# A change to a kernel

A Trainium2 kernel in raw Bass for eight cores. Each change is traced through the code before it is run; then its result is given, and at the end why.

## The inputs

The reference program's inputs, by name, type and shape, before any split over the cores:

~~~text
x: float32 [128, 64, 256]
adj: float32 [64, 64]
L0_gnn_Wg0: float32 [256, 256]
L0_gnn_bg0: float32 [256]
L0_gnn_Wg1: float32 [256, 256]
L0_gnn_bg1: float32 [256]
L0_gnn_Wih: float32 [4, 1024, 256]
L0_gnn_Whh: float32 [4, 1024, 256]
L0_gnn_bih: float32 [4, 1024]
L0_gnn_bhh: float32 [4, 1024]
L1_gnn_W1: float32 [256, 512]
L1_gnn_W2: float32 [512, 1024]
L1_gnn_W3: float32 [1024, 256]
L2_gnn_W1: float32 [256, 128]
L2_gnn_b1: float32 [128]
L2_gnn_W2: float32 [128, 256]
L2_gnn_b2: float32 [256]
L3_gnn_W_lin: float32 [256, 256]
L3_gnn_W_val: float32 [256, 256]
L3_gnn_a: float32 [4, 64]
L3_gnn_W_out: float32 [256, 256]
L3_gnn_src: int32 [512]
L3_gnn_dst: int32 [512]
~~~

## The kernel

This version passes the check below. Parts that the changes do not touch are left out, as marked.

~~~python
from contextlib import ExitStack
import concourse.bass as bass
from concourse import mybir
ALU = mybir.AluOpType
ACT = mybir.ActivationFunctionType
F32 = mybir.dt.float32
BF16 = mybir.dt.bfloat16
F32R = mybir.dt.float32r
I32 = mybir.dt.int32
AX_X = mybir.AxisListType.X
CORES = 8
BATCH, T, D = 128 // CORES, 64, 256
P = 128
GB = BATCH
GT = GB * T
TILES = GT // P
HALF = TILES // 2
HN = HALF * P
EDGES = 512
HEADS = 4
CH = EDGES // P
ROWS = GB * HEADS
BANK = 512
# ... lines 24 to 26 left out
SECTIONS = 24
MID = T // 2
NARROWINGS = 3
# ... lines 30 to 41 stand in the diff
def col(ap):
    return ap.rearrange("p (n o) -> p n o", o=1)
def lstm_units():
# ... lines 45 to 51 left out
UNIT_AT = {u: n for n, u in enumerate(UNITS)}
FORGETS = [sum(1 for x in UNITS[:n] if x[2] > 0) for n in range(NU + 1)]
AX, H1, Y0, H2, RANK = 0, 2, 4, 6, 8
# ... lines 55 to 64 stand in the diff
S2U = ZZ + 1
W2U = S2U + 8
B2U = W2U + 1
# ... lines 68 to 71 left out
XWQU = XW1U + 2
HID = XWQU + 2
SEEDS = (H1, H1 + 1, H2, H2 + 1, X2, X2 + 1, HID)
SLOTS = 3
# ... lines 76 to 99 left out
class Semaphores:
    def __init__(self, ctx, nc):
        def sem(name):
            return ctx.enter_context(nc.semaphore(name))
# ... lines 104 to 107 left out
        self.lstm_in, self.w1_in = sem("lstm_weights_in"), sem("layer1_weights_in")
        self.centre_made, self.parts_sb, self.wa_sb = sem("centring_made"), sem("weighted_queries_sb"), sem("head_sums_sb")
        self.edges_in, self.w23_in = sem("edges_in"), sem("layers23_weights_in")
        self.made, self.blocks_made, self.bias_made = sem("iotas_made"), sem("blocks_made"), sem("lstm_bias_made")
# ... lines 112 to 116 left out
        self.filled, self.emptied = sem("psum_filled"), sem("psum_emptied")
# ... lines 118 to 120 left out
        self.pool_own = sem("pool_own")
        self.mean_sb, self.sq_sb, self.scale_sb = sem("mean_sb"), sem("squares_sb"), sem("scale_sb")
        self.norm_sb = [sem("first_half_normed"), sem("second_half_normed")]
# ... lines 124 to 134 left out
        N = T
# ... lines 136 to 146 left out
        self.YT = sb("b_yt", [P, 2, GT])
# ... lines 148 to 150 left out
        self.ecol = sb("b_ecol", [P, 2, CH])
# ... lines 152 to 173 left out
        N = T
        self.pidx_i, self.iota_i = sb("pidx_i", [P, P], I32), sb("iota_i", [P, P], I32)
        self.pidx, self.iota = sb("pidx", [P, P]), sb("iota", [P, P])
        self.ones = sb("ones", [N, P])
# ... lines 178 to 187 left out
def layers_0_1(nc, dram, keep):
    N = T
    with ExitStack() as ctx:
        def sb(name, shape, dt=F32):
            return ctx.enter_context(nc.sbuf_tensor(name, shape, dt))
        S = Semaphores(ctx, nc)
        ps = keep["ps"]
        ident, E, X, lstm_w = keep["ident"], keep["edges"], keep["X"], keep["lstm_w"]
        hh = Householder(sb)
        adj, adjT = sb("adj_sb", [N, N]), sb("adjT_sb", [P, N])
        bda, bdw = sb("bd_adjT", [P, P]), sb("bd_wT", [P, P])
# ... lines 199 to 219 left out
        WXT = lstm_w[:, 12288:14336].rearrange("p (c n) -> p c n", c=2)
# ... lines 221 to 225 left out
        sums, sumsq, nmean = (sb(n, [P, TILES]) for n in ("row_sums", "row_squares", "neg_mean"))
        var, rstd, shift = (sb(n, [P, TILES]) for n in ("row_var", "row_rstd", "row_shift"))
        tri = Tridiagonal(sb)
        E6, E7 = ps[:, 6, :], ps[:, 7, :]
        def banks(unit):
            b = 2 * (unit % SLOTS)
            return ps[:, b:b + 2, :]
# ... lines 233 to 237 left out
        def _(sp):
# ... lines 239 to 243 left out
            for h in range(2):
                quarter = slice(HALF * h, HALF * h + HALF // 2)
                sp.dma_start(X[:, quarter, :], x_rows[:, quarter, :]).then_inc(S.x_in[h], 16)
# ... lines 247 to 257 left out
            for tile, name in ((W1, "L1_W1"), (W2, "L1_W2"), (W3, "L1_W3")):
                sp.dma_start(tile[:, :, :], dram[name].rearrange(by_rows, p=P)).then_inc(S.w1_in, 16)
# ... lines 260 to 282 left out
        def _(pool):
            g = nc.gpsimd
            g.iota(hh.pidx_i[:, :], pattern=[[0, P]], base=0, channel_multiplier=1).then_inc(S.made, 1)
            g.iota(hh.iota_i[:, :], pattern=[[1, P]], base=0, channel_multiplier=0).then_inc(S.made, 1)
            g.memset(hh.mhalf_pow[:, :], -0.5).then_inc(S.made, 1)
            g.memset(hh.ones[:, :], 1.0).then_inc(S.made, 1)
# ... lines 289 to 291 left out
            g.iota(E.node_i[:, :], pattern=[[0, 1]], base=0, channel_multiplier=1).then_inc(S.made, 1)
            g.iota(E.col_i[:, :], pattern=[[0, 2], [1, N]], base=0, channel_multiplier=0).then_inc(S.made, 1)
            g.iota(E.pos_i[:, :], pattern=[[1, EDGES]], base=0, channel_multiplier=0).then_inc(S.made, 1)
            g.iota(E.key_i[:, :], pattern=[[P, CH]], base=0, channel_multiplier=1).then_inc(S.made, 1)
# ... lines 296 to 311 left out
            node, src_f, dst_f, ecol = E.node, E.src_f, E.dst_f, E.ecol
# ... lines 313 to 329 left out
            pool.wait_ge(S.emptied, RANK + 1)
# ... lines 331 to 353 left out
            g.tensor_scalar(CENTRE[:, 0, :], ident[:, :], -1.0 / D, None, ALU.add).then_inc(S.centre_made, 1)
            g.memset(CENTRE[:, 1, :], -1.0 / D).then_inc(S.centre_made, 1)
            def layer_norm(half_at, n):
                first, second = slice(0, HALF), slice(HALF, TILES)
                def mean(t, unit):
                    pool.wait_ge(S.emptied, unit + 1)
                    g.tensor_scalar(nmean[:, t], sums[:, t], -1.0 / D, None, ALU.mult).then_inc(S.mean_sb, 1)
                def root(t, k):
                    pool.wait_ge(S.sq_sb, k)
                    chain(g.tensor_scalar(var[:, t], sumsq[:, t], 1.0 / D, LN_EPS, ALU.mult, ALU.add))
                    chain(g.tensor_tensor(rstd[:, t], var[:, t], E.mhalf[:, :], ALU.pow))
# ... lines 365 to 367 left out
                    mean(second, half_at + 1)
                else:
                    mean(second, half_at + 1)
# ... lines 371 to 378 stand in the diff
                    pool.wait_ge(S.filled, XTU + 2)
                    for q in range(HALF, TILES):
                        g.tensor_scalar(X[:, q, :], X[:, q, :], nmean[:, q:q + 1], rstd[:, q:q + 1], ALU.add, ALU.mult)
            layer_norm(TOK, 0)
            pool.wait_ge(S.emptied, COLS + 1)
# ... lines 384 to 387 left out
            pool.wait_ge(S.emptied, AA + 1)
            g.tensor_tensor(E.ES[0:N, :], E.ES[0:N, :], E.SRC[0:N, :], ALU.mult).then_inc(S.z_in, 1)
            pool.wait_ge(S.emptied, WCU + 1)
# ... lines 391 to 402 left out
            pool.wait_ge(S.emptied, XW1U + 2)
            chain(g.tensor_tensor(E.XWa[:, :, :], E.XWa[:, :, :], col(rstd[:, :]).to_broadcast([P, TILES, HEADS]), ALU.mult))
        @block.tensor
        def _(pe):
            def eigen_matmuls():
# ... lines 408 to 423 left out
                nc.tensor.transpose(E7[0:N, 128:128 + P], hh.M[:, :], ident[:, :]).then_inc(S.tr_out, 1)
                yield SETUP_COLS
                for it in range(1 + NARROWINGS):
# ... lines 427 to 429 left out
                    if it == 0:
                        yield POINT_COLS
                        pe.wait_ge(S.points_in, 1)
                        mm(E7[:, 448:449], tri.left_of[:, :], tri.one[:, :], start=True, stop=True).then_inc(S.points_out, 1)
                    yield PASS_COLS[it] if it < NARROWINGS else LAST_COLS
                pe.wait_ge(S.tr_in, 2)
                mm(E7[0:N, 320:384], hh.ones[:, 0:N], hh.DG[:, :], start=True, stop=True).then_inc(S.tr_out, 1)
                yield FACTOR_COLS
                pe.wait_ge(S.tr_in, 3)
                mm(E7[:, 384:448], keep["bd_UT"][:, :], tri.QP[:, :], start=True, stop=True).then_inc(S.tr_out, 1)
                yield SWAP_COLS
                pe.wait_ge(S.tr_in, 4)
                mm(E7[0:N, 448:512], ident[:, N:P], tri.ZP[:, :], start=True, stop=True).then_inc(S.tr_out, 1)
                yield SIGN_COLS
                pe.wait_ge(S.tr_in, 5)
                mm(E7[0:N, 128:128 + P], tri.Zs[:, :], tri.pair_sum[0:N, :], start=True, stop=True).then_inc(S.tr_out, 1)
                yield OUT_COLS
                pe.wait_ge(S.tr_in, 6)
# ... lines 448 to 454 stand in the diff
                    n *= size
# ... lines 456 to 462 stand in the diff
                    return nc.tensor.matmul(out[:, part:n], lhsT, high, **flags)
                ins = nc.tensor.matmul(out, lhsT, rhs, **flags)
                left[0] -= n
# ... lines 466 to 471 stand in the diff
            def slot(unit):
                if unit >= SLOTS:
                    pe.wait_ge(S.emptied, unit - SLOTS + 1)
                return banks(unit)
            def open_for_seed(unit, opened=S.opened):
                any_16 = hh.ones[:, :].bitcast(BF16)
                for c in range(2):
# ... lines 479 to 484 stand in the diff
                        last = mm(out[:, c, t * P:(t + 1) * P], src[:, tok + t, chunk * P:(chunk + 1) * P], mat[:, :],
                                  start=first, stop=(first or t == HALF - 1))
                return last
# ... lines 488 to 490 left out
            nc.tensor.matmul(E6[:, 0:N], hh.ones[:, :], adjT[0:N, :], start=True, stop=True)\
                .then_inc(S.rowsum_ps, 1)
            pe.wait_ge(S.blocks_made, 1)
# ... lines 494 to 500 stand in the diff
            mix_nodes(slot(AX + 1), X, range(2), bda, True, HALF).then_inc(S.filled, 1)
            open_for_seed(H1 + 1)
            pe.wait_ge(S.w0_in, 32)
            for h in range(2):
                out = slot(H1 + h)
                pe.wait_ge(S.emptied, AX + h + 1)
                pe.wait_ge(S.seeded, h + 1)
                for oc in range(2):
                    for kc in range(2):
                        last = mm(out[:, oc, :], Wg0[:, kc, oc * P:(oc + 1) * P], AXT[:, kc, h * HN:(h + 1) * HN],
                                  start=False, stop=(kc == 1))
                last.then_inc(S.filled, 1)
            for h in range(2):
                out = slot(Y0 + h)
                pe.wait_ge(S.emptied, H1 + h + 1)
# ... lines 516 to 522 left out
            for h in range(2):
                out = slot(H2 + h)
                pe.wait_ge(S.emptied, Y0 + h + 1)
                pe.wait_ge(S.seeded, 2 + h + 1)
                last = mix_nodes(out, Y, range(2), bda, False, 4 * h)
                last.then_inc(S.filled, 1)
            out = slot(RANK)
            pe.wait_ge(S.smaller_sb, CH)
            for c in range(CH):
                for k in range(CH):
# ... lines 533 to 542 stand in the diff
                src = HT if p == 1 else HB
                gates = (0, 1, 3) if step == 0 else (0, 1, 2, 3)
                wide = {0: 0, 1: 2, 2: 1, 3: 3}
                def part(fc, weights, rhs, first, final):
# ... lines 547 to 553 left out
                if (p, step) == (MAX_SKIP, 0):
                    slot(LSTM + u + 1)
                    for half, done in enumerate((UNIT_AT[(3, 0, 2, 1)] + 1, windows_done(p, tile))):
                        pe.wait_ge(S.h_sb, done)
                        cols = slice(half * P, half * P + P)
# ... lines 559 to 569 left out
                if (p, tile) == (1, 2):
                    pe.wait_ge(S.emptied, H2 + 2)
                if step == 0 and windows_done(p, tile):
                    pe.wait_ge(S.h_sb, windows_done(p, tile))
                for fc in range(2):
                    slot(LSTM + u + fc)
                    last = part(fc, Wih[:, p - 1], lambda kc: windows(src, kc, p, tile, step), True, step == 0)
                    if step == 0:
                        last.then_inc(S.filled, 1)
                if step > 0:
                    pe.wait_ge(S.h_sb, UNIT_AT[(p, tile, step - 1, 1)] + 1)
# ... lines 581 to 587 stand in the diff
                    mm(out[:, j, :], ident[:, :], X[:, 4 * h + 2 * j:4 * h + 2 * j + 2, :], start=True, stop=False)
            pe.wait_ge(S.h_sb, NU)
            pe.wait_ge(S.kept_sb, 2)
            for h in range(2):
                out = banks(TOK + h)
                for j in range(2):
                    for t in range(2):
                        for fc in range(2):
                            tok = (4 * h + 2 * j + t) * P
                            last = mm(out[:, j, t * D + fc * P:t * D + (fc + 1) * P], HF[:, fc, tok:tok + P],
                                      ident[:, :], start=False, stop=(t == 1 and fc == 1))
                last.then_inc(S.filled, 1)
            out = slot(SORT)
            pe.wait_ge(S.place_sb, CH)
            for q in range(2):
                for c in range(CH):
# ... lines 604 to 623 stand in the diff
            for c in range(2):
                for at, w in ((0, slice(Q_AT, V_AT)), (D, slice(0, HIDDEN))):
                    for kc in range(2):
                        mm(out[:, c, at:at + w.stop - w.start], CENTRE[:, (kc + c) % 2, :], E.W[:, kc, w],
# ... lines 628 to 637 stand in the diff
                            last = mm(out[:, t, :], WXT[:, kc, tok:tok + P], W1[:, kc, :], start=(kc == 0),
                                      stop=(kc == 1))
                    last.then_inc(S.filled, 1)
            pe.wait_ge(S.dst_made, 1)
            mm(slot(AA)[0:N, 0, :], E.adjT[:, :], E.DST[0:N, :], start=True, stop=True).then_inc(S.filled, 1)
            for h in range(2):
                for j in range(2):
                    out = slot(WSU + 2 * h + j)
                    pe.wait_ge(S.emptied, S1U + 2 * h + 2)
                    mix_nodes(out, S1, range(2 * j, 2 * j + 2), bdw, True, 4 * h).then_inc(S.filled, 1)
            pe.wait_ge(S.z_in, 1)
            mm(slot(ZZ)[:, 0, :], hh.ones[:, :], E.ES[0:N, :], start=True, stop=True).then_inc(S.filled, 1)
            for h in range(2):
                for j in range(4):
                    out = slot(S2U + 4 * h + j)
                    pe.wait_ge(S.emptied, WSU + 2 * h + 2)
# ... lines 654 to 659 left out
            for unit, left_side in ((W2U, lambda kc: W2T[:, kc, :]),
                                    (B2U, lambda kc: E.b2_col[:, kc:kc + 1].to_broadcast([P, P]))):
                out = slot(unit)
                if unit == W2U:
                    pe.wait_ge(S.emptied, WCU + 1)
# ... lines 665 to 669 left out
            for h in range(2):
                out = slot(Y3 + h)
                pe.wait_ge(S.emptied, S2U + 4 * h + 4)
# ... lines 673 to 678 left out
            for h in range(2):
                out = slot(X2 + h)
                pe.wait_ge(S.emptied, Y3 + h + 1)
                pe.wait_ge(S.seeded, 4 + h + 1)
                for j in range(2):
                    t = 4 * h + 2 * j
                    last = mm(out[:, j, :], bdw[:, :], Y1[:, t:t + 2, :], start=False, stop=True)
                last.then_inc(S.filled, 1)
            for h in range(2):
                out = slot(XTU + h)
# ... lines 689 to 696 stand in the diff
                    last = mm(out, XT[:, kc, (4 * h + t) * P:(4 * h + t + 1) * P], w[:, kc, :], start=(kc == 0),
                              stop=(kc == 1))
                return last
            for h in range(2):
                out = slot(XW1U + h)
                pe.wait_ge(S.emptied, XTU + h + 1)
                for t in range(HALF):
# ... lines 704 to 706 left out
            for h in range(2):
                out = slot(XWQU + h)
                for t in range(HALF):
# ... lines 710 to 725 left out
        def _(act):
# ... lines 727 to 729 left out
            for h in range(2):
                quarter = slice(HALF * h + HALF // 2, HALF * h + HALF)
                act.dma_start(X[:, quarter, :], x_rows[:, quarter, :]).then_inc(S.x_in[h], 16)
# ... lines 733 to 735 left out
            def empty(unit, out, func):
                act.wait_ge(S.filled, unit + 1)
                a(out, banks(unit), func).then_inc(S.emptied, 1)
            def by_tiles(unit):
                return banks(unit).rearrange("p b (t n) -> p (b t) n", n=D)
            def norm_sums(unit, half):
# ... lines 742 to 745 left out
                last.then_inc(S.emptied, 1)
            def norm_squares(half):
                act.wait_ge(S.mean_sb, half + 1)
# ... lines 749 to 752 left out
            def norm_scale(half):
                act.wait_ge(S.scale_sb, half // 2 + 1)
                t0 = (half % 2) * HALF
                for t in range(t0, t0 + HALF):
                    last = a(X[:, t, :], X[:, t, :], ACT.Identity, bias=shift[:, t:t + 1], scale=rstd[:, t:t + 1])
                last.then_inc(S.norm_sb[1], 1)
# ... lines 759 to 770 left out
            a(rowsum[:, :], E6[:, 0:N], ACT.Copy).then_inc(S.rowsum_sb, 1)
# ... lines 772 to 784 left out
            for h in range(2):
                act.wait_ge(S.filled, H2 + h + 1)
                for nodes in (slice(0, T),) if h == 0 else (slice(0, MID), slice(MID, T)):
# ... lines 788 to 790 left out
                    last.then_inc(S.emptied if nodes.stop == T else S.first_nodes_sb, 1)
            act.wait_ge(S.filled, RANK + 1)
            a(E.rank[:, :], banks(RANK)[:, 0, 0:CH], ACT.Copy).then_inc(S.emptied, 1)
            act.wait_ge(S.bias_made, 1)
            for u, (p, tile, step, fc) in enumerate(UNITS):
# ... lines 796 to 806 left out
                gate(3, 3, ACT.Sigmoid).then_inc(S.emptied, 1)
                act.wait_ge(S.c_sb, u + 1)
                a(GATE[:, (LSTM + u) % SLOTS, 1, 0:n], C[:, tile % 2, fc, 0:n], ACT.Tanh).then_inc(S.tanh_sb, 1)
                if (p, step) == (MAX_SKIP, 1):
                    act.wait_ge(S.h_sb, windows_done(MAX_SKIP, 0))
                    a(HF[:, fc, :].rearrange("q (b w s) -> q b w s", w=T // MAX_SKIP, s=MAX_SKIP)[:, :, :, 0:MAX_SKIP - 1],
                      HB[:, fc, :].rearrange("q (w s b) -> q b w s", s=MAX_SKIP, b=GB)[:, :, :, 0:MAX_SKIP - 1],
                      ACT.Copy).then_inc(S.kept_sb, 1)
            norm_sums(TOK, 0)
# ... lines 816 to 832 stand in the diff
            act.wait_ge(S.filled, AA + 1)
            a(E.ES[0:N, :], banks(AA)[0:N, 0, :], ACT.Copy).then_inc(S.emptied, 1)
            for h in range(2):
                for j in range(2):
                    empty(WSU + 2 * h + j, WS[:, h, 2 * j:2 * j + 2, :], ACT.Copy)
            act.wait_ge(S.filled, ZZ + 1)
            a(E.LOGA[:, :], banks(ZZ)[:, 0, :], ACT.Ln, bias=E.eps[:, 0:1]).then_inc(S.emptied, 1)
            for h in range(2):
                for j in range(4):
                    empty(S2U + 4 * h + j, S2[:, h, 2 * j:2 * j + 2, :], ACT.Relu)
                if h == 0:
                    act.wait_ge(S.parts_sb, 1)
                    for c in range(2):
                        for head in range(HEADS):
                            d = slice(head * D // HEADS, (head + 1) * D // HEADS)
                            last = a(PARTS[:, c, d], PARTS[:, c, d], ACT.Copy, scale=0.2, accum_out=E.W[:, c, A_AT + head:A_AT + head + 1])
                    last.then_inc(S.wa_sb, 1)
# ... lines 850 to 856 stand in the diff
                if h == 0:
                    act.wait_ge(S.norm_sb[1], 1)
                    seed_residual(X2 + 1, 1)
            norm_sums(X2, 2)
            norm_sums(X2 + 1, 3)
            empty(XTU, XT[:, :, 0:HN], ACT.Copy)
            norm_squares(2)
            empty(XTU + 1, XT[:, :, HN:GT], ACT.Copy)
            norm_squares(3)
            def scaled(unit, out, h):
                act.wait_ge(S.filled, unit + 1)
                for t in range(HALF if h == 0 else HALF // 2):
                    last = a(out[:, 4 * h + t, :], by_tiles(unit)[:, t, :], ACT.Copy, scale=rstd[:, 4 * h + t:4 * h + t + 1])
# ... lines 870 to 876 stand in the diff
                for t in range(4 * h, 4 * h + 4):
                    at = t % 2 * Q_AT
                    a(XW1[:, t, :], banks(XW1U + h)[:, t % HALF // 2, at:at + HIDDEN], ACT.Copy, scale=rstd[:, t:t + 1])
                a(E.XWa[:, 4 * h:4 * h + 4, :].rearrange("p (b t) h -> p b t h", b=2),
                  banks(XW1U + h)[:, :, 0:2 * Q_AT].rearrange("p b (t n) -> p b t n", n=Q_AT)[:, :, :, A_AT:Q_AT],
                  ACT.Copy).then_inc(S.emptied, 1)
            scaled(XWQU, XWQ, 0).then_inc(S.emptied, 1)
            act.wait_ge(S.opened, SEEDS.index(HID) + 1)
            a(banks(HID).rearrange("p b (t n) -> p (b t) n", n=HIDDEN),
              E.b1[:, :].rearrange("p (o n) -> p o n", o=1).to_broadcast([P, TILES, HIDDEN]), ACT.Copy)
            scaled(XWQU + 1, XWQ, 1).then_inc(S.emptied, 1)
        @block.vector
        def _(dve):
# ... lines 890 to 897 left out
            def link(ins, wait=True):
                t = tick(ins)
                if wait:
                    after(t)
            M, V, U, R, sc, above = hh.M, hh.V, hh.U, hh.R, hh.sc, hh.above
            pidx, iota = hh.pidx, hh.iota
# ... lines 904 to 906 left out
            link(v.tensor_copy(pidx[:, :], hh.pidx_i[:, :]), wait=False)
# ... lines 908 to 923 left out
            last.then_inc(S.blocks_made, 1)
# ... lines 925 to 938 left out
            last.then_inc(S.blocks_made, 1)
# ... lines 940 to 954 left out
            def constants():
                for half in range(2):
                    r = slice(half * N, half * N + N)
                    yield tick(v.tensor_copy(tri.pair_sum[r, :].rearrange("p (b n) -> p b n", n=N),
                                             ident[r, r].rearrange("p (o n) -> p o n", o=1).to_broadcast([N, 2, N])))
# ... lines 960 to 965 left out
                yield tick(v.tensor_scalar(tri.steps[:, :], iota[:, 0:SECTIONS], 1.0, None, ALU.add))
                yield tick(v.scalar_tensor_tensor(tri.all_steps[:, :], tri.lane[:, :].to_broadcast([P, SECTIONS]),
                                                  float(SECTIONS), tri.steps[:, :], ALU.mult, ALU.add))
                yield tick(v.tensor_tensor(tri.right[:, :], iota[0:N, 0:N], pidx[0:N, 0:N], ALU.subtract))
                yield tick(v.tensor_scalar(tri.right[:, :], tri.right[:, :], -1.0, None, ALU.is_equal))
            made = constants()
# ... lines 972 to 983 stand in the diff
def reflect(nc, dve, S, hh, ident, E7, row_and_x, tick, after, k):
    N = T
    v = nc.vector
# ... lines 987 to 989 left out
    mx, xrow = E7[:, 0:N], E7[:, N:2 * N]
    alpha = xrow[:, first:at]
    guess, root2, root4, vcol, tu = (E7[:, q:q + 1] for q in range(REFLECT_AT, REFLECT_AT + 5))
    U = E7[:, REFLECT_AT + N:REFLECT_AT + 2 * N]
    one_hot = E7[:, REFLECT_AT + 2 * N + first:REFLECT_AT + 2 * N + at]
# ... lines 995 to 1055 left out
class Tridiagonal:
    def __init__(self, sb):
        N = T
# ... lines 1059 to 1066 left out
        self.lam, self.steps, self.rc, self.cnt = (sb(n, [P, SECTIONS]) for n in ("lam", "steps", "rc", "cnt"))
        self.all_steps = sb("all_steps", [P, SECTIONS])
        self.st = sb("st", [P, 64])
        place = sb("points_then_pivots", [P, 16 * N])
        self.found = place[:, 0:N * SECTIONS // 2].rearrange("p (n s) -> p n s", n=N)
# ... lines 1072 to 1075 left out
                               for q in range(2))
        self.QP6, self.product = (place[0:N, 13 * N + 6 * q:13 * N + 6 * q + 6] for q in range(2))
        self.Z, self.Zs = sb("Z", [N, N]), sb("Zs", [N, N])
# ... lines 1079 to 1085 stand in the diff
    pair_sum, shifted, pivot, halves = tri.pair_sum, tri.shifted, tri.pivot, tri.halves
    lam, steps, rc, cnt, lane = tri.lam, tri.steps, tri.rc, tri.cnt, tri.lane[:, :]
    st_lanes = tri.st
# ... lines 1089 to 1092 left out
    v.tensor_tensor(hh.DG[:, :], hh.M[0:N, :], ident[0:N, 0:N], ALU.mult).then_inc(S.tr_in, 1)
    dve.wait_ge(S.tr_out, 1)
    tick(v.tensor_copy(E_all[:, 0:N - 1], E7[:, 2 * N - 2:N - 1:-1]))
    t_e = tick(v.tensor_copy(E_all[:, N - 1:N], E7[:, 2 * N - 1:2 * N]))
    t_d = tick(v.tensor_copy(D_[:, ::-1], E7[:, 0:N]))
# ... lines 1098 to 1130 left out
    def count(it, places):
# ... lines 1132 to 1152 left out
        t_inv = tick(v.reciprocal(rc[N:P, :], pivot[N:P, end, :]))
# ... lines 1154 to 1157 left out
        link(v.tensor_scalar(halves[N:P, 0, :], rc[N:P, :], nE2_end[N:P, MID - 1:MID], None, ALU.mult))
        v.tensor_scalar(halves[:, 0, :], halves[:, 0, :], 1e30, -1e30, ALU.min, ALU.max).then_inc(S.halves_in, 1)
        dve.wait_ge(S.halves_out, it + 1)
    def narrow(left):
        link(v.scalar_tensor_tensor(st[:, 0:1], left, st[:, 4:5], st[:, 0:1], ALU.mult, ALU.add), wait=False)
        link(v.tensor_scalar(st[:, 4:5], st[:, 4:5], 1.0 / (SECTIONS + 1), None, ALU.mult))
# ... lines 1164 to 1176 stand in the diff
    narrow(E7[:, 448:449])
    for it in range(1, 1 + NARROWINGS):
        count(it, steps)
        link(v.tensor_scalar(rc[:, :], meeting, 0.0, tri.lane_less[:, :], ALU.is_ge, ALU.add))
        link(v.tensor_tensor(cnt[:, :], under, rc[:, :], ALU.is_le))
        link(v.tensor_reduce(st[:, 5:6], cnt[:, :], AX_X, ALU.add))
        narrow(st[:, 5:6])
    lamc = st[:, 6:7]
    link(v.scalar_tensor_tensor(lamc, st[:, 4:5], 0.5 * (SECTIONS + 1), st[:, 0:1], ALU.mult, ALU.add))
    v.tensor_scalar(hh.DG[:, :], ident[0:N, 0:N], lamc[0:N], None, ALU.mult).then_inc(S.tr_in, 1)
# ... lines 1187 to 1192 left out
        last = start + way * (size - 1)
# ... lines 1194 to 1250 left out
    link(v.tensor_tensor(swap[:, :], pair_sum[:, :], ident[:, :], ALU.subtract), wait=False)
# ... lines 1252 to 1260 left out
    link(v.tensor_copy(tri.ZP[:, K:N], dlt[:, K:N]), wait=False)
# ... lines 1262 to 1274 left out
    link(v.memset(swap[:, :], 0.0), wait=False)
    after(t_inv)
    t_root = tick(v.scalar_tensor_tensor(root, inv, n2, guess, ALU.mult, ALU.add))
    link(v.memset(keep["bd_U"][:, :], 0.0), wait=False)
# ... lines 1279 to 1338 left out
    link(v.scalar_tensor_tensor(high, d_high, k47, leaf, ALU.mult, ALU.add))
    link(v.tensor_tensor(d_inner, low, high, ALU.subtract))
    link(v.scalar_tensor_tensor(inner, d_inner, low_side[:, 1:2], high, ALU.mult, ALU.add))
# ... lines 1342 to 1349 stand in the diff
        r = slice(half * N, half * N + N)
        link(v.tensor_copy(bdu[r, r], E7[r, 0:N]), wait=False)
        link(v.tensor_copy(bdut[r, r], E7[r, N:2 * N]), wait=(half == 1))
PIECES = [(15, -1, 16, 15), (16, 1, 16, 15), (31, -1, 32, 31), (32, 1, 32, 31), (47, -1, 16, 47), (48, 1, 16, 47)]
def layers_2_3(nc, dram, keep):
    N = T
# ... lines 1356 to 1358 left out
    SLOTS = (0, 2, 6)
    BUFFERS = len(SLOTS)
    with ExitStack() as ctx:
        def sb(name, shape, dt=F32):
            return ctx.enter_context(nc.sbuf_tensor(name, shape, dt))
        def sem(name):
            return ctx.enter_context(nc.semaphore(name))
        ps = keep["ps"]
        ident, bdu, bdut, X, E = keep["ident"], keep["bd_U"], keep["bd_UT"], keep["X"], keep["edges"]
        W2, b2, W2c, b2c, Wout, APAD, YT = E.W2, E.b2, E.W2c, E.b2c, E.Wout, E.APAD, E.YT
# ... lines 1369 to 1391 left out
        rstd, shift = sb("b_rstd", [P, TILES]), sb("b_shift", [P, TILES])
# ... lines 1393 to 1395 left out
        x3_ps, raw_sb, norm_sb, added_sb = sem("x3_ps"), sem("x3_raw_sb"), sem("x3_normed_sb"), sem("x3_added_sb")
# ... lines 1397 to 1412 left out
        stored, own, pool_own = sem("out_stored"), sem("b_dve_own"), sem("b_pool_own")
# ... lines 1414 to 1429 left out
        def _(pool):
            g = nc.gpsimd
            pool.wait_ge(sums_sb, 1)
            for k, (vector, x) in enumerate(((b2[:, :], X), (b2c[:, HEADS:], XWQ))):
                g.tensor_scalar(b2s[:, k, :], vector, sums[:, 0:1], None, ALU.mult).then_inc(pool_s, 1)
                pool.wait_ge(pool_s, k + 1)
                g.tensor_tensor(x[:, HALF:TILES, :], x[:, HALF:TILES, :],
                                b2s[:, k:k + 1, :].to_broadcast([P, HALF, D]), ALU.add).then_inc(biased_sb, 1)
# ... lines 1438 to 1443 left out
            for h in range(2):
                t = slice(4 * h, 4 * h + 4)
                pool.wait_ge(var_ready, h + 1)
                g.tensor_tensor(rstd[:, t], var[:, t], E.mhalf[:, :], ALU.pow).then_inc(rstd_ready, 1)
# ... lines 1448 to 1456 left out
            for t in range(TILES):
                pool.wait_ge(raw_sb, t // HALF + 1)
                g.tensor_scalar(XR[:, t, :], XR[:, t, :], mv[:, t, 0:1], rstd[:, t:t + 1], ALU.subtract, ALU.mult)\
                    .then_inc(norm_sb, 1)
            pool.wait_ge(at_sb, 1)
            for t in range(TILES + 5):
# ... lines 1463 to 1468 left out
                if t >= 5:
                    u = slice(t - 5, t - 4)
                    pool.wait_ge(var4_ready, t - 4)
                    g.tensor_tensor(rstd[:, u], var[:, u], E.mhalf[:, 0:1], ALU.pow).then_inc(pool_own, 1)
                    pool.wait_ge(pool_own, t - 4)
                    g.tensor_tensor(shift[:, u], mv[:, u, 0], rstd[:, u], ALU.mult).then_inc(rstd4_ready, 1)
        @block.tensor
        def _(pe):
# ... lines 1477 to 1510 left out
            def transposed(h, bank):
                pe.wait_ge(norm_sb, 4 * h + 4)
# ... lines 1513 to 1528 left out
            def pairs(b):
# ... lines 1530 to 1534 left out
                else:
                    pe.wait_ge(qx_in[t // HALF], 64)
# ... lines 1537 to 1547 left out
            def scores(b):
# ... lines 1549 to 1551 left out
                for part, R in enumerate((RH, RL)):
                    pe.wait_ge((relu_high_sb, relu_low_sb)[part], b + 1)
# ... lines 1554 to 1636 left out
        def _(act):
# ... lines 1638 to 1642 left out
            def copied(h, x, bank, done):
                act.wait_ge(opened, h + 1)
                act.wait_ge(biased_sb, h + 1)
                a(tiles_of(bank), x[:, HALF:TILES, :], ACT.Copy).then_inc(done, 1)
            for h in range(2):
                act.wait_ge(uh_ps, h + 1)
                a(UHT[:, h * HN:(h + 1) * HN], ps[:, HID_BANKS[1] + h, :], ACT.Copy).then_inc(uh_sb, 1)
            def raw(h):
                act.wait_ge(var_ready, h + 1)
                a(XR[:, 4 * h:4 * h + 4, :], tiles_of(X3_BANKS[h]), ACT.Copy).then_inc(raw_sb, 1)
            def queries(h):
                act.wait_ge(q_ps, 2 * h + 2)
                act.wait_ge(rstd_ready, h + 1)
                for t in range(HALF):
                    u = 4 * h + t
                    a(QH[:, u, :], tiles_of(Q_BANKS[h])[:, t, :], ACT.Copy, scale=rstd[:, u:u + 1]).then_inc(qh_sb, 1)
# ... lines 1659 to 1662 left out
            for b in range(GB):
# ... lines 1664 to 1669 left out
                slot = SLOTS[b % len(SLOTS)]
                a(RH[:, b % BUFFERS, :, :], ps[:, slot:slot + 2, :], ACT.Relu).then_inc(relu_high_sb, 1)
            act.wait_ge(score_ps, GB)
            a(ESL[:, :], ps[ROWS:2 * ROWS, 4, :], ACT.Copy).then_inc(low_score_sb, 1)
            for h in range(2):
                act.wait_ge(xv_ps, h + 1)
                bank = SLOTS[(GB - 3 + h) % len(SLOTS)]
                a(XRT[:, :, h * HN:(h + 1) * HN], ps[:, bank:bank + 2, :], ACT.Copy).then_inc(xv_sb, 1)
            a(warm[:, :], ident[0:1, 0:1], ACT.Exp)
            def values(h):
                act.wait_ge(val_ps, h + 1)
                a(VAL[:, 4 * h:4 * h + 4, :], tiles_of(2 * h), ACT.Copy).then_inc(val_sb, 1)
# ... lines 1682 to 1684 left out
            a(EXT[:, :, :], ps[:, 7, 0:CH * ROWS].rearrange("p (c r) -> p c r", c=CH), ACT.Copy).then_inc(ext_sb, 1)
            a(sources_ps, SRCT[:, :, :], ACT.Copy).then_inc(sources_in, 1)
# ... lines 1687 to 1713 left out
        def _(dve):
# ... lines 1715 to 1767 left out
            for b in range(GB):
# ... lines 1769 to 1773 left out
                slot = SLOTS[b % len(SLOTS)]
# ... lines 1775 to 1807 left out
            for t in range(TILES + 4):
# ... lines 1809 to 1813 left out
                if u >= 0:
                    dve.wait_ge(fin_ps, u + 1)
                    dve.wait_ge(norm_sb, u + 1)
# ... lines 1817 to 1833 left out
def build(nc, x, adj, adjT, Wg0, bg0, Wg1, bg1, WihT, WhhT, bih, bhh, L1_W1, L1_W2, L1_W3, L2_W1, L2_b1, L2_W2, L2_b2,
# ... lines 1835 to 1839 left out
    with ExitStack() as ctx:
        def sb(name, shape, dt=F32):
            return ctx.enter_context(nc.sbuf_tensor(name, shape, dt))
        keep = {n: sb(n, [P, P]) for n in ("ident", "bd_U", "bd_UT")}
        keep["X"] = sb("x", [P, TILES, D])
        keep["ps"] = ctx.enter_context(nc.psum_tensor("ps", [P, 8, BANK], F32))
# ... lines 1846 to 1879 left out
~~~

## The check

Each version is built for the chip and then run in the instruction-level simulator with its race detector on. The run must end, and the outputs must be finite and agree with the reference within bounds. A version can fail by a data race, a semaphore race, a deadlock, NaN or inf, wrong values, a read of memory that it has not written, or a refusal by the build. The simulator fills memory that was never written with NaN and refuses most reads of bytes that still belong to an earlier tile. The race detector takes semaphore waits and drains, with what follows from them, as order. Queue order serves between TensorE's matmuls and transposes, except in the row-tile case below; on another engine it does not order a compute instruction's write after an earlier compute instruction's read, whatever the distance. It also counts as data races, when nothing orders them, two engines on one PSUM bank and 32-partition quadrant, reads included; two matmuls from different row tiles of one tiling mode into one bank and quadrant; and two Pool instructions in which different Q7 cores both read or both write the same 16 partitions, the cores being counted from each operand's start partition. A wait on an engine's compute instruction covers its earlier compute instructions. Most reads of SBUF or PSUM bytes last written under another tensor's name are refused, padding included.

## Change 1, to the kernel above

~~~diff
--- before.py
+++ after.py
@@ -30,12 +30,14 @@
 REFLECTIONS = T - 2
 SQRT_MAGIC = 0x1FBB4F2E
 REFLECT_COLS = 1650
+FIRST_REFLECT_COLS = 1250
+RANK_COLS = 1300
 REFLECT_AT = 2 * T
-SETUP_COLS = 13800
-POINT_COLS = 3450
+SETUP_COLS = 16600
+POINT_COLS = 1750
 PASS_COLS = (12700, 13300, 13300)
 LAST_COLS = 1000
-FACTOR_COLS = 17000
+FACTOR_COLS = 17300
 SWAP_COLS = 1400
 SIGN_COLS = 4900
 OUT_COLS = 300
@@ -55,10 +57,10 @@
 LSTM = 9
 TOK = LSTM + NU
 SORT = TOK + 2
-WX = SORT + 1
-COLS = WX + 2
-WCU = COLS + 1
-S1U = WCU + 1
+WCU = SORT + 1
+COLS = WCU + 2
+WXU = (WCU + 1, WCU + 3)
+S1U = WCU + 4
 AA = S1U + 4
 WSU = AA + 1
 ZZ = WSU + 4
@@ -371,8 +373,8 @@
                     root(first, 2 * n + 1)
                     pool.wait_ge(S.filled, XTU + 1)
                 for q in range(HALF):
-                    last = g.tensor_scalar(X[:, q, :], X[:, q, :], nmean[:, q:q + 1], rstd[:, q:q + 1], ALU.add, ALU.mult)
-                last.then_inc(S.norm_sb[0], 1)
+                    g.tensor_scalar(X[:, q, :], X[:, q, :], nmean[:, q:q + 1], rstd[:, q:q + 1], ALU.add, ALU.mult)\
+                        .then_inc(S.norm_sb[0], 1)
                 root(second, 2 * n + 2)
                 g.tensor_tensor(shift[:, second], nmean[:, second], rstd[:, second], ALU.mult).then_inc(S.scale_sb, 1)
                 if n == 1:
@@ -448,7 +450,7 @@
                 mm(E7[:, 0:N], tri.QT2[:, :], tri.Z2[:, 0:N], start=True, stop=True)
                 mm(E7[:, N:2 * N], tri.Z2[:, :], tri.QT2[:, 0:N], start=True, stop=True).then_inc(S.tr_out, 1)
             eigen = eigen_matmuls()
-            left, lstm = [1 << 30], [False]
+            left, halving = [1 << 30], [False]
             def mm(out, lhsT, rhs, **flags):
                 n = 1
                 for size in rhs.shape[1:]:
@@ -456,7 +458,7 @@
                 outer = len(rhs.shape) == 3
                 w = rhs.shape[1] // 2
                 part = w * rhs.shape[2] if outer else w
-                if lstm[0] and n > P and left[0] <= part and not flags["start"]:
+                if halving[0] and n > P and left[0] <= part and not flags["start"]:
                     low, high = (rhs[:, 0:w, :], rhs[:, w:, :]) if outer else (rhs[:, 0:w], rhs[:, w:])
                     nc.tensor.matmul(out[:, 0:part], lhsT, low, start=False, stop=False)
                     left[0] = next(eigen, 1 << 30) - (n - part)
@@ -466,6 +468,10 @@
                 if left[0] <= 0:
                     left[0] = next(eigen, 1 << 30)
                 return ins
+            def due(cols):
+                left[0] -= cols
+                if left[0] <= 0:
+                    left[0] = next(eigen, 1 << 30)
             def serve(cols):
                 next(eigen)
                 left[0] = cols
@@ -479,6 +485,7 @@
                     last = nc.tensor.matmul(slot(unit)[:, c, :], any_16[:, 0:P], any_16[:, 0:1].to_broadcast([N, BANK]),
                                             start=True, stop=False)
                 last.then_inc(opened, 1)
+                due(BANK // 2)
             def mix_nodes(out, src, chunks, mat, first, tok):
                 for c, chunk in enumerate(chunks):
                     for t in range(HALF):
@@ -494,7 +501,8 @@
             pe.wait_ge(S.norm_in, 1)
             nc.tensor.matmul(E7[0:N, 0:N], hh.ones[:, 0:N], hh.DG[:, :], start=True, stop=True)
             nc.tensor.matmul(E7[0:N, N:2 * N], hh.SUP[:, :], hh.V[0:N, :], start=True, stop=True).then_inc(S.norm_ps, 1)
-            serve(REFLECT_COLS)
+            halving[0] = True
+            serve(FIRST_REFLECT_COLS)
             pe.wait_ge(S.x_in[0], 32)
             mix_nodes(slot(AX), X, range(2), bda, True, 0).then_inc(S.filled, 1)
             pe.wait_ge(S.x_in[1], 32)
@@ -533,10 +541,10 @@
                     last = nc.tensor.matmul(out[:, 0, c:c + 1], SMALLER[:, k, c * P:(c + 1) * P], E.one_16[:, :],
                                             start=(c == 0 and k == 0), stop=(c == CH - 1 and k == CH - 1))
             last.then_inc(S.filled, 1)
+            due(RANK_COLS)
             pe.wait_ge(S.lstm_in, 16 * (2 * MAX_SKIP - 1))
             pe.wait_ge(S.emptied, H2 + 1)
             pe.wait_ge(S.first_nodes_sb, 1)
-            lstm[0] = True
             for u in range(0, NU, 2):
                 p, tile, step, _ = UNITS[u]
                 n = width(p, tile)
@@ -581,7 +589,7 @@
                     for fc in range(2):
                         part(fc, Whh[:, p - 2], lambda kc: HS[:, (step - 1) % 2, tile, kc, 0:n], False, True)\
                             .then_inc(S.filled, 1)
-            lstm[0] = False
+            halving[0] = False
             for h in range(2):
                 out = slot(TOK + h)
                 for j in range(2):
@@ -604,20 +612,6 @@
                     last = mm(out[:, q, :], E.ecol_16[:, q, c:c + 1].to_broadcast([P, P]), PLACE[:, c, :],
                               start=(c == 0), stop=(c == CH - 1))
             last.then_inc(S.filled, 1)
-            pe.wait_ge(S.w1_in, 48)
-            pe.wait_ge(S.blocks_made, 2)
-            for h in range(2):
-                out = slot(WX + h)
-                pe.wait_ge(S.norm_sb[h], 1)
-                mix_nodes(out, X, range(2), bdw, True, 4 * h).then_inc(S.filled, 1)
-            out = slot(COLS)
-            pe.wait_ge(S.emptied, SORT + 1)
-            for q in range(2):
-                for c in range(CH):
-                    last = nc.tensor.matmul(out[:, 0, q * CH + c:q * CH + c + 1],
-                                            E.YT[0:1, 1, q * EDGES + c * P:q * EDGES + (c + 1) * P], hh.ones[0:1, 0:1],
-                                            start=(q == 0 and c == 0), stop=(q == 1 and c == CH - 1))
-            last.then_inc(S.filled, 1)
             pe.wait_ge(S.centre_made, 2)
             pe.wait_ge(S.w23_in, 16 * L23_DMAS)
             out = slot(WCU)
@@ -628,10 +622,29 @@
                            start=(kc == 0), stop=(kc == 1))
                 last = mm(out[:, c, D + HIDDEN:], E.W2[:, c * P:(c + 1) * P], ident[:, :], start=True, stop=True)
             last.then_inc(S.filled, 1)
+            pe.wait_ge(S.w1_in, 48)
+            pe.wait_ge(S.blocks_made, 2)
+            out = slot(WXU[0])
+            for t in range(HALF):
+                pe.wait_ge(S.norm_sb[0], t + 1)
+                for c in range(2):
+                    last = mm(out[:, c, t * P:(t + 1) * P], X[:, t, c * P:(c + 1) * P], bdw[:, :], start=True, stop=True)
+            last.then_inc(S.filled, 1)
+            out = slot(COLS)
+            pe.wait_ge(S.emptied, SORT + 1)
+            for q in range(2):
+                for c in range(CH):
+                    last = nc.tensor.matmul(out[:, 0, q * CH + c:q * CH + c + 1],
+                                            E.YT[0:1, 1, q * EDGES + c * P:q * EDGES + (c + 1) * P], hh.ones[0:1, 0:1],
+                                            start=(q == 0 and c == 0), stop=(q == 1 and c == CH - 1))
+            last.then_inc(S.filled, 1)
+            out = slot(WXU[1])
+            pe.wait_ge(S.norm_sb[1], 1)
+            mix_nodes(out, X, range(2), bdw, True, HALF).then_inc(S.filled, 1)
             for h in range(2):
                 for j in range(2):
                     out = slot(S1U + 2 * h + j)
-                    pe.wait_ge(S.emptied, WX + h + 1)
+                    pe.wait_ge(S.emptied, WXU[h] + 1)
                     for t in range(2):
                         tok = (4 * h + 2 * j + t) * P
                         for kc in range(2):
@@ -689,8 +702,9 @@
                 pe.wait_ge(S.emptied, X2 + h + 1)
                 for t in range(HALF):
                     for c in range(2):
-                        last = mm(out[:, c, t * P:(t + 1) * P], X[:, 4 * h + t, c * P:(c + 1) * P], ident[:, :],
-                                  start=True, stop=True)
+                        last = nc.tensor.transpose(out[:, c, t * P:(t + 1) * P], X[:, 4 * h + t, c * P:(c + 1) * P],
+                                                   ident[:, :])
+                        due(P // 2)
                 last.then_inc(S.filled, 1)
             def times(out, h, t, w):
                 for kc in range(2):
@@ -816,17 +830,17 @@
             norm_squares(0)
             norm_sums(TOK + 1, 1)
             norm_squares(1)
-            norm_scale(1)
             empty(SORT, E.YT[:, 1, :].rearrange("p (b e) -> p b e", b=2), ACT.Copy)
-            for h in range(2):
-                empty(WX + h, WXT[:, :, h * HN:(h + 1) * HN], ACT.Copy)
-            act.wait_ge(S.filled, COLS + 1)
-            a(E.ecol[:, :, :].rearrange("p q c -> p (q c)"), banks(COLS)[:, 0, 0:2 * CH], ACT.Copy)\
-                .then_inc(S.emptied, 1)
             act.wait_ge(S.filled, WCU + 1)
             for at, w in ((0, E.W[:, :, Q_AT:V_AT]), (D, E.W[:, :, 0:HIDDEN])):
                 a(w, banks(WCU)[:, :, at:at + w.shape[2]], ACT.Copy)
             a(W2T[:, :, :], banks(WCU)[:, :, D + HIDDEN:], ACT.Copy).then_inc(S.emptied, 1)
+            norm_scale(1)
+            empty(WXU[0], WXT[:, :, 0:HN], ACT.Copy)
+            act.wait_ge(S.filled, COLS + 1)
+            a(E.ecol[:, :, :].rearrange("p q c -> p (q c)"), banks(COLS)[:, 0, 0:2 * CH], ACT.Copy)\
+                .then_inc(S.emptied, 1)
+            empty(WXU[1], WXT[:, :, HN:2 * HN], ACT.Copy)
             for h in range(2):
                 for j in range(2):
                     empty(S1U + 2 * h + j, S1[:, 4 * h + 2 * j:4 * h + 2 * j + 2, :], ACT.Relu)
@@ -850,7 +864,7 @@
             for unit, out in ((W2U, E.W2c), (B2U, E.b2c)):
                 act.wait_ge(S.filled, unit + 1)
                 a(out[:, :], banks(unit)[:, 0, 0:V_AT - A_AT], ACT.Copy).then_inc(S.emptied, 1)
-            act.wait_ge(S.norm_sb[0], 1)
+            act.wait_ge(S.norm_sb[0], HALF)
             seed_residual(X2, 0)
             for h in range(2):
                 empty(Y3 + h, Y1[:, 4 * h:4 * h + 4, :], ACT.Copy)
@@ -870,7 +884,7 @@
                 return last
             for h in range(2):
                 if h == 0:
-                    act.wait_ge(S.norm_sb[0], 2)
+                    act.wait_ge(S.norm_sb[0], 2 * HALF)
                 else:
                     act.wait_ge(S.scale_sb, 2)
                 act.wait_ge(S.filled, XW1U + h + 1)
@@ -972,12 +986,12 @@
             for k in range(REFLECTIONS):
                 next(made, None)
                 reflect(nc, dve, S, hh, ident, E7, ps[:, 6:8, :], tick, after, k)
-            tridiagonal_vectors(nc, dve, S, hh, tri, ident, E7, tick, after, link, keep)
-            dve.wait_ge(S.scale_sb, 2)
-            dve.wait_ge(S.filled, XWQU + 2)
-            for t in range(TILES - 2, TILES):
+            def last_query(t):
+                dve.wait_ge(S.scale_sb, 2)
+                dve.wait_ge(S.filled, XWQU + 2)
                 v.tensor_scalar(XWQ[:, t, :], banks(XWQU + 1)[:, 1, t % 2 * D:(t % 2 + 1) * D], rstd[:, t:t + 1], None,
                                 ALU.mult).then_inc(S.last_sb, 1)
+            tridiagonal_vectors(nc, dve, S, hh, tri, ident, E7, tick, after, link, keep, last_query)
 CONSTS = 12
 FIRST_CONSTS = 4
 L23_DMAS = 11 + 2 * HEADS
@@ -1079,7 +1093,7 @@
         self.BE, self.BC, self.BZ, self.BM = (sb(n, [N, 32, 6]) for n in ("BEc", "BCc", "BZc", "BMc"))
         self.zeros = sb("zeros", [N, MID - 1])
         self.QT2, self.Z2 = sb("QT2", [N, P]), sb("Z2", [N, P])
-def tridiagonal_vectors(nc, dve, S, hh, tri, ident, E7, tick, after, link, keep):
+def tridiagonal_vectors(nc, dve, S, hh, tri, ident, E7, tick, after, link, keep, last_query):
     N = T
     v = nc.vector
     D_, E_all, nE2_all, D_end, nE2_end = tri.D_, tri.E_all, tri.nE2_all, tri.D_end, tri.nE2_end
@@ -1164,13 +1178,13 @@
     meeting, under = E7[:, 256:256 + SECTIONS], E7[:, 256 + SECTIONS:256 + 2 * SECTIONS]
     count(0, tri.all_steps)
     link(v.tensor_scalar(rc[:, :], meeting, 0.0, None, ALU.is_lt))
-    link(v.tensor_tensor(cnt[:, :], rc[:, :], under, ALU.add))
     for half in range(2):
         r, q = slice(half * N, half * N + N), slice(half * SECTIONS // 2, (half + 1) * SECTIONS // 2)
-        link(v.tensor_tensor(tri.found[r, :, :], cnt[r, q].rearrange("p (o s) -> p o s", o=1)
-                             .to_broadcast([N, N, SECTIONS // 2]),
-                             hh.iota[r, 0:N].rearrange("p (n o) -> p n o", o=1).to_broadcast([N, N, SECTIONS // 2]),
-                             ALU.is_le), wait=(half == 1))
+        link(v.tensor_tensor(cnt[r, 0:SECTIONS // 2], rc[r, q], under[r, q], ALU.add), wait=(half == 1))
+    link(v.tensor_tensor(tri.found[:, :, :], cnt[:, 0:SECTIONS // 2].rearrange("p (o s) -> p o s", o=1)
+                         .to_broadcast([P, N, SECTIONS // 2]),
+                         hh.iota[:, 0:N].rearrange("p (n o) -> p n o", o=1).to_broadcast([P, N, SECTIONS // 2]),
+                         ALU.is_le))
     link(v.tensor_reduce(tri.left_of[:, 0:N], tri.found[:, :, :], AX_X, ALU.add))
     v.tensor_copy(tri.left_of[:, N:2 * N], tri.left_of[:, 0:N]).then_inc(S.points_in, 1)
     dve.wait_ge(S.points_out, 1)
@@ -1342,8 +1356,10 @@
     link(v.tensor_tensor(d_sign, s31, inner, ALU.subtract))
     link(v.scalar_tensor_tensor(sign, d_sign, k31, inner, ALU.mult, ALU.add))
     v.tensor_scalar(Zs[:, ::-1], Z[:, :], sign, None, ALU.mult).then_inc(S.tr_in, 1)
+    last_query(TILES - 2)
     dve.wait_ge(S.tr_out, 5)
     v.tensor_copy(Z2[:, :], E7[rows, 128:128 + P]).then_inc(S.tr_in, 1)
+    last_query(TILES - 1)
     dve.wait_ge(S.tr_out, 6)
     bdu, bdut = keep["bd_U"], keep["bd_UT"]
     for half in range(2):
~~~

### Trace

1. Hunks in order.
 - Unit numbers: WX, COLS, WCU become WCU, WXU[0], COLS, WXU[1].
 - Pool: `norm_sb[0]` rises once per tile.
 - TensorE: `lstm` becomes `halving`, on from the first piece; `due` added for seeds, RANK and XTU.
 - TensorE: WCU block moved up, WX split around COLS.
 - XTU: matmuls against `ident` become transposes.
 - ACT: order SORT, WCU, norm_scale, WXU[0], COLS, WXU[1]; waits of HALF and 2*HALF.
 - DVE: `last_query` moved inside the eigenvector code; `found` built in one instruction.

2. Unit numbers, with SORT = s. Before: WX s+1 and s+2, COLS s+3, WCU s+4, S1U s+5. After: WCU s+1, WXU[0] s+2, COLS `WCU + 2` = s+3, WXU[1] s+4, S1U `WCU + 4` = s+5. TensorE fills s, s+1, s+2, s+3, s+4 in that order, and ACT empties SORT, WCU, WXU[0], COLS, WXU[1] in the same order. The cumulative `filled` and `emptied` therefore still name units. AA and later units do not move.

3. Does the new order form a cycle? `slot(WCU)` needs emptied s-1, which norm_sums(TOK) gives. `slot(WXU[0])` needs s, given by norm_sums(TOK+1). `slot(COLS)` needs s+1, SORT. `slot(WXU[1])` needs s+2, WCU. ACT empties WCU before `norm_scale(1)`, and WCU's operands need `centre_made` 2, which Pool gives before `layer_norm(TOK, 0)`. WXU[1] needs `norm_sb[1]` 1 from `norm_scale(1)`, which needs `scale_sb` 1 from Pool; Pool needs `sq_sb` 2, and ACT's norm_squares(1) comes earlier. S1U needs s+3 = WXU[0] emptied, S1U+1 needs COLS, and S1U+2 also waits for WXU[1]. No cycle is printed. The SP waits in front of the layer 2/3 weight DMAs, and any aliases of W2T, are left out.

4. `norm_sb[0]` counts. The first norm gives 1, 2, 3, 4; the second gives 5 to 8. TensorE waits `t + 1`: tile 0 at 1, tile 3 at 4. Each wait covers exactly the tile read, while Pool goes on writing other tiles of X. ACT's `seed_residual` waits HALF = 4, the whole first half. XW1U waits 8, reached only after Pool's `filled >= XTU + 1` pass over the first half. The old values 1 and 2 have both been replaced in the printed code.

5. Pool's WCU and COLS waits. `emptied >= COLS + 1` still means s+4 units, COLS among them. `emptied >= WCU + 1` now comes true sooner, but ACT's last W2T copy carries that increment and so covers the E.W writes. This closes.

6. Halving from the start. The new candidates are accumulating matmuls with n > 128. In H1, `out[:, oc, :]` is two-dimensional and the right side is 512 wide, so part = 256; low goes to columns 0 to 255 and high to the rest, both with start=False. The returned matmul is the high half, and TensorE matmuls finish in order, so `last.then_inc` covers the low one. The printed eigen pieces write bank 7 only, and the left-out reflection pieces between the halves likely keep out of H1's banks too, so no has_written bit of H1's banks is cleared. Y0's lines are left out; H2's pieces are 128 wide and never split.

7. `due` duplicates the budget tail of `mm`: `left[0] -= cols`, then `next(eigen, 1 << 30)`. In open_for_seed it comes after `last.then_inc(opened, 1)`; in RANK after the `filled` increment. Nothing is inserted into an open group of the same bank.

8. XTU. `transpose(out, X chunk, ident)` computes in.T @ identity, the value of the removed matmul. Input and output are fp32, the width is 128, and each call has its own columns. The PSUM page of the Trainium skill says a transpose writes the input dtype uncast, which fits the fp32 bank. Nothing accumulates there. XW1U's first matmuls start afresh.

9. `found`. `rc` is complete before the two adds. Rows 0 to 63 take columns 0 to 11 of `rc` and `under`, rows 64 to 127 take 12 to 23, each into `cnt[r, 0:12]`. One input is SBUF and one PSUM, so at most one comes from PSUM. The second add waits and covers the first. The one 128-row compare then reads `cnt[:, 0:12]` and `iota`, both starting at partition 0. `cnt` columns 12 to 23 are not read until a later pass writes all of them. `found` has 64*12 values per row, as before.

10. `last_query(TILES - 2)` stands between tr_in 5 and the Z2 copy giving tr_in 6. It waits for `filled >= XWQU + 2`. Could TensorE reach `pe.wait_ge(S.tr_in, 6)` before finishing XWQU+1? Then DVE waits for XWQU+1 and TensorE waits for DVE: a deadlock. The column budget decides it.
 Budgets: FIRST 1250 plus about 61*1650 = 100650, SETUP 16600, POINT 1750, passes 39300, LAST 1000, FACTOR 17300, SWAP 1400, SIGN 4900, OUT 300: about 184450 before the last piece. The reflection yields are left out; one fewer gives 182800.

11. Stream columns, estimated where widths are left out: AX to H2 about 12800 with seeds, RANK 1300, LSTM about 88000 (12n for step 0, 32n for each later step, over 1024, 512, 336 and 256 columns), TOK 4096, SORT 4096, WCU about 1800, WX 2048, S1U 8192, AA 512, WSU 4096, ZZ 512, S2U about 32800, W2U and B2U about 1000, Y3 about 16400, X2 with seeds about 2560, XTU 1024, XW1U about 2100, XWQU 4096, HID seed 256. The sum is about 187700.
 The budget is not met exactly: each piece ends on a matmul boundary and overshoot is mostly dropped. 1650 in steps of 128 is really 1664, and in H1's steps of 256 it is 1792. That adds at least one to two thousand over the reflections. So the OUT piece falls at roughly 186000 before the overshoot of the later pieces is counted; to come after XWQU ends it needs about 1700 columns more, which is likely but not shown. If the trigger is the last XWQU matmul itself, its `filled` increment is attached to that earlier instruction, so no block arises. The SIGN piece needs only tr_in 5, given before `last_query`. The margin rests on overshoot and on estimated widths, but the printed numbers show no certain cycle.

12. `last_query` data. It reads bank 1 of XWQU+1's slot, while ACT's `scaled(XWQU + 1, ...)` with HALF // 2 tiles reads bank 0 only. `rstd` is covered by `scale_sb` 2. The two calls write tiles 6 and 7 and give the two `last_sb` increments as before. Z and Z2 are untouched by it.

13. Weighing. No certain fault was found. The riskiest new access is the DVE wait for XWQU+1 inside the eigen chain; the budgets ending in `OUT_COLS` likely place the tr_in 6 wait after XWQU. A deadlock is the main remaining possibility, then a hidden alias of W2T. The forecast is that the version passes.

Verdict before the run: it passes the check (chance of passing: 73 in 100).

### Result

The version passed the check. It also gave the right result on a Trainium2 chip.

## Why change 1 passed

A near version failed with a data race:

~~~text
RaceCondition: Single-core race (core 0)
READ(row_rstd) without proper synchronization with prior op WRITE(row_rstd) which is Pool instruction #185, but this READ is only synchronized with Pool instructions through #183.
Prior Instruction I-448 :  PL TensorTensor wait:S[pool_own]>=68 out=[dt.float32@row_rstd_set:[[8, 128], [1, 4]]] in=[dt.float32@row_var_set:[[8, 128], [1, 4]], dt.float32@b_mhalf_set:[[4, 128], [1, 4]]] op=AluOpType.pow  update:S[pool_own]++1
[cut]
~~~

From that version to this one:

~~~diff
--- before.py
+++ after.py
@@ -885,5 +885,5 @@
             for h in range(2):
                 if h == 0:
-                    act.wait_ge(S.norm_sb[0], 2)
+                    act.wait_ge(S.norm_sb[0], 2 * HALF)
                 else:
                     act.wait_ge(S.scale_sb, 2)
~~~

The near version shows one way to break this change: a counter whose meaning changed while one waiter kept its number. Pool now raises `S.norm_sb[0]` once per tile, so the first norm leaves it at 4 and the second takes it from 5 to 8. Before, each norm gave it one increment, after the last tile of the first half, so 2 meant the second norm.

ACT's XW1 copies use `scale=rstd[:, t:t + 1]`, and for the first half only `act.wait_ge(S.norm_sb[0], 2 * HALF)` orders them after Pool's second `pow` on `rstd[:, first]`. The fourth tile's increment of the second norm is later on Pool than that `pow`, and by the check's rule a wait on an instruction covers the earlier ones.

The near version differs in that line alone: it waits for 2, which the first norm's second tile already meets. Its message names a READ of `row_rstd` against the four-column `pow`, Pool instruction #185, with order only through #183. The printed part does not name the reader; it is likely the first XW1 copy, and #183 is likely the `mean(second, ...)` that `norm_squares(3)` waits for. `S.filled` gives no cover: Pool waits on TensorE there, not TensorE on Pool.

The rule comes from the code's counts and the message.

The trace in hindsight. The forecast was right. Step 4 has the count that the near version breaks: 1 to 4, then 5 to 8, and both ACT waits rescaled. It spoke of X's tiles and left out the `rstd` read that the wait of 8 protects.

The budget of step 10 recounts to 184450, or 182800 with one yield fewer.

Step 11's stream total of about 187700 is an estimate over left-out widths, and its S2U, Y3 and LSTM terms, and the Y0 part of "AX to H2", cannot be recounted. Step 6's "likely keep out of H1's banks" rests on left-out reflection lines. The run settles the feared cycle between `tr_in` 6 and XWQU+1, and the hidden alias of W2T: neither fails in the passing version, which also ran correctly on a chip. The size of the column margin stays unknown.

To carry over. When a change makes a semaphore rise once per tile instead of once per half, recompute every wait on it, including one whose reader needs an earlier result of the same engine, such as `rstd`, and check that an earlier round's increments cannot already satisfy it.
